# A change to a kernel

A Trainium2 kernel in Tile. Each change is traced through the code before it is run; then its result is given, and at the end why.

## The inputs

From the reference program:

~~~python
kernel_name = 'mk_xattn_seq_d1_seqx_r4_c4c494'
~~~

The reference program's inputs, by name, type and shape:

~~~text
x: float32 [32, 128, 512]
ctx_2048: float32 [32, 128, 512]
L0_xattn_ln1_w: float32 [512]
L0_xattn_ln1_b: float32 [512]
L0_xattn_ln2_w: float32 [512]
L0_xattn_ln2_b: float32 [512]
L0_xattn_maa_x: float32 [512]
L0_xattn_maa_w1: float32 [512, 160]
L0_xattn_maa_w2: float32 [5, 32, 512]
L0_xattn_maa_stack: float32 [5, 512]
L0_xattn_time_decay: float32 [512]
L0_xattn_decay_w1: float32 [512, 64]
L0_xattn_decay_w2: float32 [64, 512]
L0_xattn_faaaa: float32 [32, 16]
L0_xattn_Wr: float32 [512, 512]
L0_xattn_Wk: float32 [512, 512]
L0_xattn_Wv: float32 [512, 512]
L0_xattn_Wg: float32 [512, 512]
L0_xattn_Wo: float32 [512, 512]
L0_xattn_gn_w: float32 [512]
L0_xattn_gn_b: float32 [512]
L0_xattn_ffn_maa_k: float32 [512]
L0_xattn_ffn_maa_r: float32 [512]
L0_xattn_ffn_Wk: float32 [512, 512]
L0_xattn_ffn_Wr: float32 [512, 512]
L0_xattn_ffn_Wv: float32 [512, 512]
~~~

## The kernel

This version passes the check below.

~~~python
from contextlib import ExitStack
from itertools import chain
import concourse.bass as bass
import concourse.tile as tile
from concourse import mybir
from concourse.masks import make_identity
from concourse._compat import with_exitstack
F32 = mybir.dt.float32
I32 = mybir.dt.int32
AF = mybir.ActivationFunctionType
ALU = mybir.AluOpType
AX = mybir.AxisListType
P = 128
B, L, E = 32, 128, 512
H, S = 32, 16
NE = E // P
HE = P // S
GB = 4
NG = B // GB
N = GB * L
T2 = L // 2
DH = 8
NDH = S // DH
XM = 32
XD = 64
EPS = 1e-5
V_LN1W, V_LN1B, V_LN2W, V_LN2B, V_MAAX, V_MAA, V_TD, V_GNW, V_GNB, V_FK, V_FR = (
    0, 1, 2, 3, 4, 5, 10, 11, 12, 13, 14)
NV = 15
@with_exitstack
def rwkv6_block(ctx: ExitStack, tc: tile.TileContext, x, prev, s0, vecs, u, maa_w1, maa_w2,
                decay_w1, decay_w2, wr, wk, wv, wg, wo, fk, fr, fv, out):
    nc = tc.nc
    const = ctx.enter_context(tc.tile_pool(name="const", bufs=1))
    big = ctx.enter_context(tc.tile_pool(name="big", bufs=1))
    small = ctx.enter_context(tc.tile_pool(name="small", bufs=1))
    ps = ctx.enter_context(tc.tile_pool(name="ps", bufs=4, space=bass.MemoryType.PSUM))
    pacc = ctx.enter_context(tc.tile_pool(name="pacc", bufs=1, space=bass.MemoryType.PSUM))
    psc = ctx.enter_context(tc.tile_pool(name="psc", bufs=2, space=bass.MemoryType.PSUM))
    def load_x(g, which):
        xt = big.tile([P, GB, E], F32, tag="x", bufs=2, name=f"x{which}_{g}")
        nc.sync.dma_start(out=xt, in_=x[g * GB : (g + 1) * GB].rearrange("b t e -> t b e"))
        return xt
    def weight(ap, name):
        t = big.tile([P, NE, E], F32, tag="wt", bufs=2, name=name)
        nc.sync.dma_start(out=t, in_=ap.rearrange("(c p) o -> p c o", p=P))
        return t
    data = [dict() for _ in range(NG)]
    data[0]["x"] = load_x(0, 0)
    vec = const.tile([P, NV, NE], F32, name="vec")
    nc.sync.dma_start(out=vec, in_=vecs)
    pv = const.tile([P, 2, NE, B], F32, name="pv")
    nc.sync.dma_start(out=pv, in_=prev)
    u_sb = const.tile([P, S], F32, name="u_sb")
    for b in range(GB):
        nc.sync.dma_start(out=u_sb[b * H : (b + 1) * H, :], in_=u)
    w1_sb = const.tile([P, NE, 5 * XM], F32, name="w1_sb")
    nc.sync.dma_start(out=w1_sb, in_=maa_w1.rearrange("(c p) o -> p c o", p=P))
    w2a = const.tile([4 * XM, E], F32, name="w2a")
    nc.sync.dma_start(out=w2a, in_=maa_w2[0 : 4 * XM, :])
    w2b = const.tile([XM, E], F32, name="w2b")
    nc.sync.dma_start(out=w2b, in_=maa_w2[4 * XM : 5 * XM, :])
    dw1_sb = const.tile([P, NE, XD], F32, name="dw1_sb")
    nc.sync.dma_start(out=dw1_sb, in_=decay_w1.rearrange("(c p) o -> p c o", p=P))
    dw2_sb = const.tile([XD, E], F32, name="dw2_sb")
    nc.sync.dma_start(out=dw2_sb, in_=decay_w2)
    ident = const.tile([P, P], F32, name="ident")
    make_identity(nc, ident)
    mhalf = const.tile([P, GB], F32, name="mhalf")
    nc.gpsimd.memset(mhalf, -0.5)
    def rsqrt(x, name):
        y = small.tile([P, P], F32, tag="rsy", name=f"rsy_{name}")
        t = small.tile([P, P], F32, tag="rst", name=f"rst_{name}")
        nc.vector.tensor_scalar(t.bitcast(I32), x.bitcast(I32), 1, None, ALU.logical_shift_right)
        nc.vector.tensor_scalar(y.bitcast(I32), t.bitcast(I32), -1.0, float(0x5F3759DF), ALU.mult, ALU.add)
        for _ in range(3):
            nc.vector.tensor_tensor(t, y, y, ALU.mult)
            nc.vector.scalar_tensor_tensor(t, t, -0.5, x, ALU.mult, ALU.mult)
            nc.vector.scalar_tensor_tensor(y, t, 1.5, y, ALU.add, ALU.mult)
        return y
    def col(v, e):
        return vec[:, v, e : e + 1]
    def bt(ap):
        return ap.rearrange("p (b t) -> p b t", t=L)
    def layernorm_T(g, src, xh, vw, vb, which):
        stats = small.tile([P, GB, 6], F32, tag="stats", bufs=2, name=f"stats{which}_{g}")
        mv = small.tile([P, GB, 2], F32, tag="mv", bufs=2, name=f"mv{which}_{g}")
        for b in range(GB):
            nc.vector.bn_stats(stats[:, b, :], src[:, b, :])
            nc.vector.bn_aggr(mv[:, b, :], stats[:, b, :])
            if b % 2:
                yield
        rstd = small.tile([P, GB], F32, tag="rstd", bufs=2, name=f"rstd{which}_{g}")
        nc.vector.tensor_scalar(rstd, mv[:, :, 1], EPS, None, ALU.add)
        nc.gpsimd.tensor_tensor(rstd, rstd, mhalf, ALU.pow)
        nb = small.tile([P, GB], F32, tag="nb", bufs=2, name=f"nb{which}_{g}")
        nc.vector.scalar_tensor_tensor(nb, mv[:, :, 0], -1.0, rstd, ALU.mult, ALU.mult)
        for b in range(GB):
            nc.scalar.activation(xh[:, b, :], src[:, b, :], AF.Identity, bias=nb[:, b : b + 1],
                                 scale=rstd[:, b : b + 1])
        yield
        xnT = big.tile([P, NE * GB, L + 1], F32, tag="xnT", bufs=1, name=f"xnT{which}_{g}")
        nc.scalar.copy(xnT[:, :, 0].rearrange("p (e b) -> p e b", b=GB),
                       pv[:, 1 - which, :, g * GB : (g + 1) * GB])
        for e in range(NE):
            pt = ps.tile([P, N], F32, tag="ps", name=f"pt{which}_{g}_{e}")
            for b in range(GB):
                nc.tensor.transpose(pt[:, b * L : (b + 1) * L], xh[:, b, e * P : (e + 1) * P], ident)
            nc.scalar.activation(xnT[:, e * GB : (e + 1) * GB, 1 : L + 1], bt(pt), AF.Identity,
                                 bias=col(vb, e), scale=col(vw, e))
            yield
        sx = big.tile([P, NE, N], F32, tag="sx", bufs=1, name=f"sx{which}_{g}")
        nc.vector.tensor_tensor(
            sx.rearrange("p e (b t) -> p (e b) t", t=L), xnT[:, :, 0:L], xnT[:, :, 1 : L + 1], ALU.subtract)
        return xnT, sx
    def mixtile(name):
        return big.tile([P, NE, N], F32, tag="xmix", bufs=3, name=name)
    def mix(g, name, xnT, sx, v):
        o = mixtile(f"{name}_{g}")
        for e in range(NE):
            nc.vector.scalar_tensor_tensor(bt(o[:, e, :]), bt(sx[:, e, :]), col(v, e),
                                           xnT[:, e * GB : (e + 1) * GB, 1 : L + 1], ALU.mult, ALU.add)
        return o
    def project(g, name, w, xin):
        for e in range(NE):
            p = ps.tile([P, N], F32, tag="ps", name=f"{name}_{g}_{e}")
            for c in range(NE):
                nc.tensor.matmul(p, lhsT=w[:, c, e * P : (e + 1) * P], rhs=xin[:, c, :],
                                 start=(c == 0), stop=(c == NE - 1))
            yield e, p
    def to_lanes(dst, src):
        for e in range(NE):
            for b in range(GB):
                q = b * H + e * HE
                nc.sync.dma_start(out=dst[q : q + HE, :, :], in_=src[:, e, b * L : (b + 1) * L])
    def front(g, d):
        xt = d["x"]
        wkt = weight(wk, f"wk_{g}")
        xnT, sx = yield from layernorm_T(g, xt, xt, V_LN1W, V_LN1B, 0)
        yield
        xin = mix(g, "xin", xnT, sx, V_MAAX)
        pm = ps.tile([P, N], F32, tag="ps", name=f"pm_{g}")
        for c in range(NE):
            nc.tensor.matmul(pm, lhsT=w1_sb[:, c, 0 : 4 * XM], rhs=xin[:, c, :],
                             start=(c == 0), stop=(c == NE - 1))
        pm2 = ps.tile([P, N], F32, tag="ps", name=f"pm2_{g}")
        for c in range(NE):
            nc.tensor.matmul(pm2[0:XM, :], lhsT=w1_sb[:, c, 4 * XM : 5 * XM], rhs=xin[:, c, :],
                             start=(c == 0), stop=(c == NE - 1))
        yield
        tha = small.tile([4 * XM, N], F32, tag="tha", name=f"tha_{g}")
        nc.scalar.activation(tha, pm, AF.Tanh)
        thb = small.tile([XM, N], F32, tag="thb", name=f"thb_{g}")
        nc.scalar.activation(thb, pm2[0:XM, :], AF.Tanh)
        yield
        def mixed(m):
            x5 = mixtile(f"x5_{g}_{m}")
            lo, w2 = (tha[m * XM : (m + 1) * XM, :], w2a[m * XM : (m + 1) * XM, :]) if m < 4 else (thb, w2b)
            for e in range(NE):
                pp = ps.tile([P, N], F32, tag="ps", name=f"px_{g}_{m}_{e}")
                nc.tensor.matmul(pp, lhsT=w2[:, e * P : (e + 1) * P], rhs=lo, start=True, stop=True)
                nc.vector.scalar_tensor_tensor(x5[:, e, :], pp, col(V_MAA + m, e), sx[:, e, :], ALU.add, ALU.mult)
                yield
            x5v = x5.rearrange("p e (b t) -> p (e b) t", t=L)
            nc.vector.tensor_tensor(x5v, x5v, xnT[:, :, 1 : L + 1], ALU.add)
            return x5
        x5 = yield from mixed(1)
        yield
        pd = ps.tile([P, N], F32, tag="ps", name=f"pd_{g}")
        for c in range(NE):
            nc.tensor.matmul(pd[0:XD, :], lhsT=dw1_sb[:, c, :], rhs=x5[:, c, :], start=(c == 0), stop=(c == NE - 1))
        dlo = small.tile([XD, N], F32, tag="dlo", name=f"dlo_{g}")
        nc.scalar.activation(dlo, pd[0:XD, :], AF.Tanh)
        yield
        ev = mixtile(f"wT_{g}")
        for e in range(NE):
            p = ps.tile([P, N], F32, tag="ps", name=f"pw_{g}_{e}")
            nc.tensor.matmul(p, lhsT=dw2_sb[:, e * P : (e + 1) * P], rhs=dlo, start=True, stop=True)
            nc.scalar.activation(ev[:, e, :], p, AF.Exp, bias=col(V_TD, e))
            yield
        nc.scalar.activation(ev, ev, AF.Exp, scale=-1.0)
        d["w"] = big.tile([P, S, L], F32, tag="w", bufs=1, name=f"w_{g}")
        to_lanes(d["w"], ev)
        yield
        for m, name, w, nxt in ((0, "k", wkt, wv), (2, "v", None, wr), (3, "r", None, wg)):
            wt, wnext = (w or wnext), weight(nxt, f"wt{m}_{g}")
            x5 = yield from mixed(m)
            yield
            ev = mixtile(f"{name}T_{g}")
            for e, p in project(g, f"p{name}", wt, x5):
                yield
                nc.scalar.copy(ev[:, e, :], p)
                yield
            d[name] = big.tile([P, S, L], F32, tag=name, bufs=2, name=f"{name}_{g}")
            to_lanes(d[name], ev)
            yield
        x5 = yield from mixed(4)
        yield
        gate = d["gate"] = big.tile([P, NE, N], F32, tag="gate", bufs=2, name=f"gate_{g}")
        for e, p in project(g, "pg", wnext, x5):
            yield
            th = small.tile([P, N], F32, tag="th", name=f"thg_{g}_{e}")
            nc.scalar.activation(th, p, AF.Tanh, scale=0.5)
            nc.vector.scalar_tensor_tensor(gate[:, e, :], th, 1.0, p, ALU.add, ALU.mult)
            yield
    def wkv(g, d, side, total):
        r, k, v, w = d["r"], d["k"], d["v"], d["w"]
        pair = lambda ap: ap.rearrange("p c (n j) -> p c n j", j=2)
        r2, k2, v2, w2 = pair(r), pair(k), pair(v), pair(w)
        st = small.tile([P, S, S], F32, tag="st", bufs=2, name=f"st_{g}")
        nc.sync.dma_start(out=st, in_=s0[g * P : (g + 1) * P, :].rearrange("p (k d) -> p k d", d=S))
        qq = mixtile(f"rk_{g}").rearrange("p e (q t) -> p (e q) t", t=L)
        nc.vector.tensor_tensor(qq, r, k, ALU.mult)
        rk = small.tile([P, L], F32, tag="rk", name=f"rks_{g}")
        nc.vector.tensor_scalar(rk, qq[:, 0, :], u_sb[:, 0:1], None, ALU.mult)
        for q in range(1, S):
            nc.vector.scalar_tensor_tensor(rk, qq[:, q, :], u_sb[:, q : q + 1], rk, ALU.mult, ALU.add)
        pp = small.tile([P, S, T2], F32, tag="pp", name=f"pp_{g}")
        nc.vector.tensor_tensor(pp, r2[:, :, :, 1], k2[:, :, :, 0], ALU.mult)
        a10 = small.tile([P, T2], F32, tag="a10", name=f"a10_{g}")
        nc.vector.tensor_reduce(a10, pp.rearrange("p k n -> p n k"), AX.X, ALU.add)
        w01 = small.tile([P, S, T2], F32, tag="w01", name=f"w01_{g}")
        nc.vector.memset(w01[:, :, 0:1], 0.0)
        nc.vector.tensor_tensor(w01[:, :, 1:T2], w2[:, :, 0 : T2 - 1, 0], w2[:, :, 0 : T2 - 1, 1], ALU.mult)
        nc.vector.tensor_tensor(k2[:, :, :, 0], k2[:, :, :, 0], w2[:, :, :, 1], ALU.mult)
        nc.vector.tensor_tensor(r2[:, :, :, 1], r2[:, :, :, 1], w2[:, :, :, 0], ALU.mult)
        ysb = d["y"] = big.tile([P, GB * H, S], F32, tag="y", bufs=1, name=f"y_{g}")
        done, units = 0, NDH * (S + 1)
        for dh in range(NDH):
            ds = slice(dh * DH, (dh + 1) * DH)
            acc = pacc.tile([P, DH, P], F32, tag="acc", name=f"acc_{g}_{dh}")
            for q in range(S + 1):
                rm = big.tile([P, DH, L], F32, tag="rm", bufs=2, name=f"rm_{g}_{dh}_{q}")
                rm2 = pair(rm)
                if q < S:
                    sc = psc.tile([P, DH, T2], F32, tag="sc", name=f"sc_{g}_{dh}_{q}")
                    nc.scalar.copy(sc, w01[:, q : q + 1, :].to_broadcast([P, DH, T2]))
                    am = big.tile([P, DH, L], F32, tag="am", bufs=1, name=f"am_{g}_{dh}_{q}")
                    am2 = pair(am)
                    nc.gpsimd.tensor_tensor(am, v[:, ds, :], k[:, q : q + 1, :].to_broadcast([P, DH, L]), ALU.mult)
                    a = big.tile([P, DH, T2], F32, tag="a", bufs=2, name=f"a_{g}_{dh}_{q}")
                    nc.scalar.copy(a[:, :, 0], st[:, q, ds])
                    nc.gpsimd.tensor_tensor(a[:, :, 1:T2], am2[:, :, 0 : T2 - 1, 0], am2[:, :, 0 : T2 - 1, 1], ALU.add)
                    scf = sc.rearrange("p d n -> p (d n)")
                    nc.vector.tensor_tensor_scan(scf, scf, a.rearrange("p d n -> p (d n)"), 0.0, ALU.mult, ALU.add)
                    nc.vector.tensor_tensor(
                        rm2, sc.unsqueeze(3).to_broadcast([P, DH, T2, 2]),
                        r2[:, q : q + 1, :, :].to_broadcast([P, DH, T2, 2]), ALU.mult)
                else:
                    nc.vector.tensor_tensor(rm, v[:, ds, :], rk.unsqueeze(1).to_broadcast([P, DH, L]), ALU.mult)
                    am = big.tile([P, DH, L], F32, tag="am", bufs=1, name=f"am_{g}_{dh}_{q}")
                    nc.vector.tensor_tensor(am[:, :, 0:T2], v2[:, ds, :, 0],
                                            a10.unsqueeze(1).to_broadcast([P, DH, T2]), ALU.mult)
                    nc.vector.tensor_tensor(rm2[:, :, :, 1], rm2[:, :, :, 1], am[:, :, 0:T2], ALU.add)
                for i in range(DH):
                    nc.tensor.matmul(acc[:, i, :], lhsT=rm[:, i, :], rhs=ident, is_transpose=True,
                                     start=(q == 0 and i % 4 == 0), stop=(q == S), skip_group_check=True)
                done += 1
                for _ in range(total * done // units - total * (done - 1) // units):
                    next(side, None)
            nc.scalar.copy(ysb.rearrange("p l d -> p d l")[:, ds, :], acc)
        for _ in side:
            pass
    def norm(g, d):
        y = d["y"]
        m1 = small.tile([P, P], F32, tag="m1", name=f"m1_{g}")
        nc.vector.tensor_reduce(m1, y, AX.X, ALU.add)
        nc.vector.tensor_scalar(m1, m1, 1.0 / S, None, ALU.mult)
        nc.vector.tensor_tensor(y, y, m1.unsqueeze(2).to_broadcast([P, P, S]), ALU.subtract)
        yield
        sq = mixtile(f"sq_{g}").rearrange("p e (l d) -> p (e l) d", d=S)
        nc.scalar.activation(sq, y, AF.Square)
        yield
        m2 = small.tile([P, P], F32, tag="m2", name=f"m2_{g}")
        nc.vector.tensor_reduce(m2, sq, AX.X, ALU.add)
        nc.vector.tensor_scalar(m2, m2, 1.0 / S, EPS, ALU.mult, ALU.add)
        rs = rsqrt(m2, f"gn_{g}")
        nc.vector.tensor_tensor(y, y, rs.unsqueeze(2).to_broadcast([P, P, S]), ALU.mult)
        yield
        yf = y.rearrange("p l d -> p (l d)")
        att = d["att"] = mixtile(f"att_{g}")
        for e in range(NE):
            pt = ps.tile([P, N], F32, tag="ps", name=f"pa_{g}_{e}")
            for b in range(GB):
                q = b * E + e * P
                nc.tensor.transpose(pt[:, b * L : (b + 1) * L], yf[:, q : q + P], ident)
            nc.scalar.activation(att[:, e, :], pt, AF.Identity, bias=col(V_GNB, e), scale=col(V_GNW, e))
            yield
    def back(g, d):
        wot = weight(wo, f"wo_{g}")
        x1 = load_x(g, 1)
        att, gate = d["att"], d["gate"]
        nc.vector.scalar_tensor_tensor(att, att, 0.5, gate, ALU.mult, ALU.mult)
        fkt = weight(fk, f"fk_{g}")
        yield
        for b in range(GB):
            p = ps.tile([P, E], F32, tag="ps", name=f"po_{g}_{b}")
            for c in range(NE):
                nc.tensor.matmul(p, lhsT=att[:, c, b * L : (b + 1) * L], rhs=wot[:, c, :],
                                 start=(c == 0), stop=(c == NE - 1))
            yield
            nc.vector.tensor_tensor(x1[:, b, :], p, x1[:, b, :], ALU.add)
            yield
        xh = mixtile(f"xh_{g}")
        xnT, sx = yield from layernorm_T(g, x1, xh, V_LN2W, V_LN2B, 1)
        yield
        xk = mix(g, "xk", xnT, sx, V_FK)
        frt = weight(fr, f"fr_{g}")
        yield
        kk = mixtile(f"kk_{g}")
        for e, p in project(g, "pk", fkt, xk):
            yield
            nc.scalar.activation(kk[:, e, :], p, AF.Relu)
            nc.scalar.activation(kk[:, e, :], kk[:, e, :], AF.Square)
            yield
        xr = mix(g, "xr", xnT, sx, V_FR)
        fvt = weight(fv, f"fv_{g}")
        yield
        for b in range(GB):
            p = ps.tile([P, E], F32, tag="ps", name=f"pr_{g}_{b}")
            for c in range(NE):
                nc.tensor.matmul(p, lhsT=xr[:, c, b * L : (b + 1) * L], rhs=frt[:, c, :],
                                 start=(c == 0), stop=(c == NE - 1))
            th = small.tile([P, E], F32, tag="th", name=f"thr_{g}_{b}")
            nc.scalar.activation(th, p, AF.Tanh, scale=0.5)
            yield
            p = ps.tile([P, E], F32, tag="ps", name=f"pv_{g}_{b}")
            for c in range(NE):
                nc.tensor.matmul(p, lhsT=kk[:, c, b * L : (b + 1) * L], rhs=fvt[:, c, :],
                                 start=(c == 0), stop=(c == NE - 1))
            yield
            nc.vector.scalar_tensor_tensor(th, th, 1.0, p, ALU.add, ALU.mult)
            nc.vector.scalar_tensor_tensor(x1[:, b, :], th, 0.5, x1[:, b, :], ALU.mult, ALU.add)
            nc.sync.dma_start(out=out[g * GB + b], in_=x1[:, b, :])
            yield
    n_front = 0
    for _ in front(0, data[0]):
        n_front += 1
    n_back = 45
    for g in range(NG):
        parts, total = [], 0
        if g > 0:
            parts += [norm(g - 1, data[g - 1]), back(g - 1, data[g - 1])]
            total += n_back
        if g + 1 < NG:
            def nxt(g=g):
                data[g + 1]["x"] = load_x(g + 1, 0)
                yield from front(g + 1, data[g + 1])
            parts.append(nxt())
            total += n_front
        wkv(g, data[g], chain(*parts), total)
    for _ in chain(norm(NG - 1, data[NG - 1]), back(NG - 1, data[NG - 1])):
        pass
def kernel(**inputs):
    import numpy as np
    import concourse.bacc as bacc
    from concourse.bass_utils import run_bass_kernel_spmd
    a = {n.removeprefix("L0_xattn_"): np.asarray(v) for n, v in inputs.items()}
    ctx = a["ctx_2048"]
    tiles = lambda v: v.reshape(v.shape[:-1] + (NE, P))
    vecs = np.stack([a["ln1_w"], a["ln1_b"], a["ln2_w"], a["ln2_b"], a["maa_x"], *a["maa_stack"],
                     a["time_decay"], a["gn_w"], a["gn_b"], a["ffn_maa_k"], a["ffn_maa_r"]])
    arrays = {
        "x": a["x"],
        "prev": tiles(ctx[:, 0:2, :]).transpose(3, 1, 2, 0),
        "s0": ctx[:, 2 : 2 + S, :].reshape(B * H, S * S),
        "vecs": tiles(vecs).transpose(2, 0, 1),
        "u": a["faaaa"],
        "maa_w1": a["maa_w1"],
        "maa_w2": a["maa_w2"].reshape(5 * XM, E),
        "decay_w1": a["decay_w1"],
        "decay_w2": a["decay_w2"],
    }
    for n, m in (("wr", "Wr"), ("wk", "Wk"), ("wv", "Wv"), ("wg", "Wg"), ("wo", "Wo"),
                 ("fk", "ffn_Wk"), ("fr", "ffn_Wr"), ("fv", "ffn_Wv")):
        arrays[n] = a[m].T
    arrays = {f"in_{n}": np.ascontiguousarray(v) for n, v in arrays.items()}
    nc = bacc.Bacc("TRN2", target_bir_lowering=False, num_devices=1)
    args = [nc.dram_tensor(n, v.shape, mybir.dt.from_np(v.dtype), kind="ExternalInput").ap()
            for n, v in arrays.items()]
    args.append(nc.dram_tensor("out_0", (B, L, E), F32, kind="ExternalOutput").ap())
    with tile.TileContext(nc) as tc:
        rwkv6_block(tc, *args)
    r = run_bass_kernel_spmd(nc, [arrays], core_ids=[0])
    return r.results[0]["out_0"]
~~~

## The check

Each version is built for the chip and then run in the instruction-level simulator with its race detector on. The run must end, and the outputs must be finite and agree with the reference within bounds. A version can fail by a data race, a semaphore race, a deadlock, NaN or inf, wrong values, a read of memory that it has not written, or a refusal by the build. The simulator fills memory that was never written with NaN and refuses most reads of bytes that still belong to an earlier tile. Tile gives a tile its slot at its first write; tiles of one tag take their slots in the order in which the code first writes them, while other ready work may be reordered; a deadlock over slots is found when the kernel is built.

## Change 1, to the kernel above

~~~diff
--- before.py
+++ after.py
@@ -21,6 +21,7 @@
 T2 = L // 2
 DH = 8
 NDH = S // DH
+SPARE = 4
 XM = 32
 XD = 64
 EPS = 1e-5
@@ -203,27 +204,38 @@
             nc.scalar.activation(th, p, AF.Tanh, scale=0.5)
             nc.vector.scalar_tensor_tensor(gate[:, e, :], th, 1.0, p, ALU.add, ALU.mult)
             yield
-    def wkv(g, d, side, total):
-        r, k, v, w = d["r"], d["k"], d["v"], d["w"]
-        pair = lambda ap: ap.rearrange("p c (n j) -> p c n j", j=2)
-        r2, k2, v2, w2 = pair(r), pair(k), pair(v), pair(w)
+    def pair(ap):
+        return ap.rearrange("p c (n j) -> p c n j", j=2)
+    def prep(g, d):
+        r, k, w = d["r"], d["k"], d["w"]
+        r2, k2, w2 = pair(r), pair(k), pair(w)
         st = small.tile([P, S, S], F32, tag="st", bufs=2, name=f"st_{g}")
         nc.sync.dma_start(out=st, in_=s0[g * P : (g + 1) * P, :].rearrange("p (k d) -> p k d", d=S))
         qq = mixtile(f"rk_{g}").rearrange("p e (q t) -> p (e q) t", t=L)
         nc.vector.tensor_tensor(qq, r, k, ALU.mult)
-        rk = small.tile([P, L], F32, tag="rk", name=f"rks_{g}")
+        yield
+        rk = small.tile([P, L], F32, tag="rk", bufs=2, name=f"rks_{g}")
         nc.vector.tensor_scalar(rk, qq[:, 0, :], u_sb[:, 0:1], None, ALU.mult)
         for q in range(1, S):
             nc.vector.scalar_tensor_tensor(rk, qq[:, q, :], u_sb[:, q : q + 1], rk, ALU.mult, ALU.add)
-        pp = small.tile([P, S, T2], F32, tag="pp", name=f"pp_{g}")
+            if q % 5 == 0:
+                yield
+        pp = mixtile(f"pp_{g}").rearrange("p e t -> p (e t)")[:, 0 : S * T2].rearrange("p (k n) -> p k n", n=T2)
         nc.vector.tensor_tensor(pp, r2[:, :, :, 1], k2[:, :, :, 0], ALU.mult)
-        a10 = small.tile([P, T2], F32, tag="a10", name=f"a10_{g}")
+        a10 = small.tile([P, T2], F32, tag="a10", bufs=2, name=f"a10_{g}")
         nc.vector.tensor_reduce(a10, pp.rearrange("p k n -> p n k"), AX.X, ALU.add)
-        w01 = small.tile([P, S, T2], F32, tag="w01", name=f"w01_{g}")
+        yield
+        w01 = small.tile([P, S, T2], F32, tag="w01", bufs=2, name=f"w01_{g}")
         nc.vector.memset(w01[:, :, 0:1], 0.0)
         nc.vector.tensor_tensor(w01[:, :, 1:T2], w2[:, :, 0 : T2 - 1, 0], w2[:, :, 0 : T2 - 1, 1], ALU.mult)
         nc.vector.tensor_tensor(k2[:, :, :, 0], k2[:, :, :, 0], w2[:, :, :, 1], ALU.mult)
         nc.vector.tensor_tensor(r2[:, :, :, 1], r2[:, :, :, 1], w2[:, :, :, 0], ALU.mult)
+        d.update(st=st, rk=rk, a10=a10, w01=w01)
+        yield
+    def wkv(g, d, side, total):
+        r, k, v = d["r"], d["k"], d["v"]
+        r2, v2 = pair(r), pair(v)
+        st, rk, a10, w01 = d["st"], d["rk"], d["a10"], d["w01"]
         ysb = d["y"] = big.tile([P, GB * H, S], F32, tag="y", bufs=1, name=f"y_{g}")
         done, units = 0, NDH * (S + 1)
         for dh in range(NDH):
@@ -256,7 +268,8 @@
                     nc.tensor.matmul(acc[:, i, :], lhsT=rm[:, i, :], rhs=ident, is_transpose=True,
                                      start=(q == 0 and i % 4 == 0), stop=(q == S), skip_group_check=True)
                 done += 1
-                for _ in range(total * done // units - total * (done - 1) // units):
+                upto = lambda n: min(total, total * n // (units - SPARE))
+                for _ in range(upto(done) - upto(done - 1)):
                     next(side, None)
             nc.scalar.copy(ysb.rearrange("p l d -> p d l")[:, ds, :], acc)
         for _ in side:
@@ -333,23 +346,24 @@
             nc.vector.scalar_tensor_tensor(x1[:, b, :], th, 0.5, x1[:, b, :], ALU.mult, ALU.add)
             nc.sync.dma_start(out=out[g * GB + b], in_=x1[:, b, :])
             yield
-    n_front = 0
-    for _ in front(0, data[0]):
-        n_front += 1
-    n_back = 45
+    def first(g):
+        if g > 0:
+            data[g]["x"] = load_x(g, 0)
+        yield from front(g, data[g])
+        yield from prep(g, data[g])
+    def last(g):
+        yield from norm(g, data[g])
+        yield from back(g, data[g])
+    n_first = sum(1 for _ in first(0))
+    n_last = 45
     for g in range(NG):
         parts, total = [], 0
         if g > 0:
-            parts += [norm(g - 1, data[g - 1]), back(g - 1, data[g - 1])]
-            total += n_back
+            parts, total = parts + [last(g - 1)], total + n_last
         if g + 1 < NG:
-            def nxt(g=g):
-                data[g + 1]["x"] = load_x(g + 1, 0)
-                yield from front(g + 1, data[g + 1])
-            parts.append(nxt())
-            total += n_front
+            parts, total = parts + [first(g + 1)], total + n_first
         wkv(g, data[g], chain(*parts), total)
-    for _ in chain(norm(NG - 1, data[NG - 1]), back(NG - 1, data[NG - 1])):
+    for _ in last(NG - 1):
         pass
 def kernel(**inputs):
     import numpy as np
~~~

### Trace

1. The diff, hunk by hunk.
   - `SPARE = 4` is a new constant.
   - The lambda `pair` becomes a nested function. The head of `wkv` moves to the generator `prep`, with yields. `rk`, `a10` and `w01` go from one buffer to `bufs=2`. `pp` leaves its own tag and becomes half of an `xmix` tile. Tiles pass through `d.update(st=..., rk=..., a10=..., w01=...)`.
   - `wkv` fetches those from `d`.
   - The pacing count becomes `upto`.
   - The driver becomes `first` and `last`, with `prep(g + 1)` now inside the side work of `wkv(g)`.

2. Names. What remains of `wkv` uses `r2`, `v2`, `v`, `k`, `st`, `rk`, `a10`, `w01` and `pair`. All are bound: `r, k, v = d["r"], d["k"], d["v"]`, `r2, v2 = pair(r), pair(v)`, and the four from `d`. `w`, `k2` and `w2` occur only in the old head, so nothing is left dangling. `pair(rm)` and `pair(am)` resolve to the nested function.

3. Is `prep(g)` fully issued before `wkv(g)` reads `d["st"]`? For g=0, `sum(1 for _ in first(0))` exhausts the generator, `prep` included. For g=1, `first(1)` is in the side chain of `wkv(0)`, and `for _ in side: pass` at the end drains what is left before `wkv(1)` is called. All four keys therefore exist.

4. Pacing. `units` = 2*17 = 34, so the divisor is 30. At done=1 the increment is total//30; at done=30, `upto` is total; at done 31 to 34 the increment is 0.
   `n_last` is 45. Counting yields, `norm` gives 1+1+1+4 = 7. `back` gives 1, 8, the layernorm's 2+1+4 = 7, 1, 1, 8, 1, 12, in all 39. The sum is 46, one above the constant. The constant only sets pace and the drain takes the remainder, so no work is lost.

5. Operation order inside `prep`. `qq` multiplies the unmodified `r` and `k`. `pp` multiplies `r2[..., 1]` by `k2[..., 0]`. Only later are `k2[..., 0]` and `r2[..., 1]` overwritten with their products by `w2`. A yield between them lets `wkv(g-1)` instructions in, but those touch `r`, `k` and `v` of g-1. The values match the old head.

6. Do `r`, `k` and `v` of two groups fit at once? They have `bufs=2`. During `wkv(0)`, tiles k_0 and k_1 are live and `prep(1)` writes k_1 in place. k_2 is first written by `to_lanes` inside `wkv(1)`, after every read of k_0 in the code. The slots alternate with no backward wait.

7. `w` has one buffer. w_1 is written by `to_lanes` in `front(1)`, during `wkv(0)`. The reads of w_0 are all in `prep(0)`: the `w01` product and the two in-place products. Those precede `wkv(0)` in the code, and `wkv` no longer reads `w`. The slot is free by earlier instructions.

8. The carried small tiles. rk_1, a10_1, w01_1 and st_1 are first written while `wkv(0)` still reads index 0 to its last unit: `rk` and `a10` in the `else` branch of dh=1, `w01` and `st` for each q<16. One buffer would make the first write of rk_1 wait for a read that comes later in the code. All four have `bufs=2`, `st` from before. Index 2 is written in `wkv(1)`, after the last read of index 0. This suspicion closes on the new `bufs=2` arguments.

9. The `xmix` tag, three slots. In `first(1)` the end of the sequence is x5 for m=4, then rk_1, pp_1; next come sq_0, att_0, xh_0, xk_0, kk_0, xr_0. `qq` is read through the q=15 step before `pp` is written, and `pp` is read by `tensor_reduce` at once. `pp_1` needs the slot of `rT_1`, three tiles back (rT, x5, rk, pp), whose lane DMAs were issued earlier. sq_0 needs the slot of x5 for m=4, already consumed by the `pg` matmuls. att_0 lives across xh_0 and ends before it; kk_0, third after att_0, needs att's slot after the `po` matmuls. `wkv`'s own body creates no `xmix` tile. No cycle arises.

10. `pp` shape. `mixtile` is [128, 4, 512], 2048 elements when flattened. The slice `0 : S * T2` is 0:1024, split as k=16, n=64. The inputs `r2[:, :, :, 1]` and `k2[:, :, :, 0]` are [128, 16, 64]. The reduce reads exactly those 1024 written elements as [128, 64, 16] into `a10` [128, 64]. The upper half is never read, so there is no unwritten read.

11. `y` has one buffer. y_1 is first written at the copy after unit 17 of `wkv(1)`. The reads of y_0 lie in the first seven steps of `last(0)`. With total at least 45, `upto(17)` is at least 25, so they are issued before. In `wkv(7)`, with total 45, the same figure of 25 holds.
    `gate` has two buffers: gate_2 is written after `last(0)` has read gate_0. `x` and `wt` keep their former order, `first` loading x where `nxt` did.

12. SBUF space, in bytes per partition. Const: about 11616.
    Big: x 16384, wt 16384, xnT 8256, sx 8192, xmix 24576, w 8192, r/k/v 49152, gate 16384, y 8192, rm 8192, am 4096, a 4096, together 172096.
    Small: stats, mv, rstd and nb 384, rsy and rst 1024, tha, thb, dlo and th 8192, st 2048, rk 1024, a10 512, w01 8192, m1 and m2 1024, together 22400.
    The total is 206112. The Trainium skill's SBUF page puts usable space near 208 KiB, 212992, leaving 6880. Growth over the old version is 768. PSUM is 4+2+2 = 8 banks, unchanged.

13. Engines and neighbours. The moved operations stay on vector with SBUF operands starting at partition 0, and the `st` DMA stays on sync. For its slot the `st` load for g+1 waits for readers of st_{g-1}, long issued, so it cannot block later lane DMAs in a cycle. Tracked tile accesses order `k2`'s in-place write after `to_lanes` and before gpsimd's reads in `wkv(g+1)`.

14. Weighing. The riskiest new access is the write of rk_{g+1}, a10_{g+1} and w01_{g+1} while `wkv(g)` still reads its own; the `bufs=2` on each closes it. The single `w` slot is closed by its reads having moved ahead of `wkv`. Space fits by 6.7 KiB. The forecast is that the version passes.

Verdict before the run: it passes the check (chance of passing: 93 in 100).

### Result

The version passed the check. It also gave the right result on a Trainium2 chip.

## Why change 1 passed

A near version deadlocked:

~~~text
DeadlockException: Deadlock detected!
Tile xnT1_0_2044 (needed by I-2045, InstTensorCopy from kernel.py::103) is waiting for a slot of tag 'xnT' of pool 'big' (bufs=1); all of that tag's slots are held by xnT0_2_1519.
Tile x1_1_2935 (needed by I-2936, InstDMACopy from kernel.py::42) is waiting for a slot of tag 'x' of pool 'big' (bufs=2); all of that tag's slots are held by x0_3_2686, x1_0_1725.
Tile a_2_0_2_2748 (needed by I-2749, InstTensorCopy from kernel.py::253) is waiting for a slot of tag 'a' of pool 'big' (bufs=2); all of that tag's slots are held by a_2_0_0_2669, a_2_0_1_2705.
[cut]
~~~

From that version to this one:

~~~diff
--- before.py
+++ after.py
@@ -22,4 +22,5 @@
 DH = 8
 NDH = S // DH
+SPARE = 4
 XM = 32
 XD = 64
@@ -220,5 +221,5 @@
             if q % 5 == 0:
                 yield
-        pp = small.tile([P, S, T2], F32, tag="pp", name=f"pp_{g}")
+        pp = mixtile(f"pp_{g}").rearrange("p e t -> p (e t)")[:, 0 : S * T2].rearrange("p (k n) -> p k n", n=T2)
         nc.vector.tensor_tensor(pp, r2[:, :, :, 1], k2[:, :, :, 0], ALU.mult)
         a10 = small.tile([P, T2], F32, tag="a10", bufs=2, name=f"a10_{g}")
@@ -232,5 +233,5 @@
         d.update(st=st, rk=rk, a10=a10, w01=w01)
         yield
-    def wkv(g, d, sides):
+    def wkv(g, d, side, total):
         r, k, v = d["r"], d["k"], d["v"]
         r2, v2 = pair(r), pair(v)
@@ -268,12 +269,10 @@
                                      start=(q == 0 and i % 4 == 0), stop=(q == S), skip_group_check=True)
                 done += 1
-                for side, total, share in sides:
-                    upto = lambda n: min(total, int(total * n / (share * units)))
-                    for _ in range(upto(done) - upto(done - 1)):
-                        next(side, None)
+                upto = lambda n: min(total, total * n // (units - SPARE))
+                for _ in range(upto(done) - upto(done - 1)):
+                    next(side, None)
             nc.scalar.copy(ysb.rearrange("p l d -> p d l")[:, ds, :], acc)
-        for side, _, _ in sides:
-            for _ in side:
-                pass
+        for _ in side:
+            pass
     def norm(g, d):
         y = d["y"]
@@ -359,10 +358,10 @@
     n_last = 45
     for g in range(NG):
-        sides = []
+        parts, total = [], 0
         if g > 0:
-            sides.append((last(g - 1), n_last, 1.0))
+            parts, total = parts + [last(g - 1)], total + n_last
         if g + 1 < NG:
-            sides.append((first(g + 1), n_first, 0.85))
-        wkv(g, data[g], sides)
+            parts, total = parts + [first(g + 1)], total + n_first
+        wkv(g, data[g], chain(*parts), total)
     for _ in last(NG - 1):
         pass
~~~

The easiest break is the one-slot tag `xnT` (`bufs=1`), which both side streams use. `layernorm_T` allocates it in `front` (xnT0) and in `back` (xnT1). Readers of xnT0 run until `mixed(4)`, readers of xnT1 until the `xr` mix.

Here `parts + [last(g - 1)]` followed by `parts + [first(g + 1)]`, passed as `chain(*parts)`, issues all of `last(g - 1)` before `first(g + 1)` starts. Every reader of one xnT tile therefore precedes the next tile's first write in code order, whatever the pacing. `sx`, also one slot, is covered the same way.

The near version put the two streams in `sides` and advanced both after each unit. In `wkv(1)`, `first(2)` wrote xnT0_2 and was still midway when `last(0)` issued the `nc.scalar.copy` into xnT1_0. The message names that pair: xnT1_0_2044 waits for the slot held by xnT0_2_1519. Remaining reads of xnT0_2, likely in the later `mixed` calls, were issued behind work depending on xnT1_0. The x1_1 and `a` waits are likely downstream, the x1_1 wait as x1_0 cannot finish. The rule, that same-tag tiles are first written in code order, is stated with the check; the message gives the holder.

The trace in hindsight. The forecast was right, but the trace did not examine the place that mattered most. Steps 3 and 11 rest on the serial side chain, and step 11 applies it to `gate`, `x` and `wt`; no step tests `xnT` or `sx`, one-slot tags that both streams share. Step 14 ranks the carried small tiles as riskiest; their `bufs=2` is real protection.

Step 9 is false in "att_0 lives across xh_0": its last reads are the `po` matmuls, issued before xh_0 is first written.

The recounts hold: 7 + 39 = 46 yields, 45*17//30 = 25, and 206112 bytes leaving 6880. The pass settles the doubts over space and slot order.

To carry over. When side generators are rescheduled around a main loop, list each one-slot tag that more than one of them allocates, and check that one generator's last read is issued before the other's first write.
